# A change to a kernel

A Trainium2 kernel in raw Bass. Each change is traced through the code before it is run; then its result is given, and at the end why.

## The kernel

This version passes the check below. Parts that the changes do not touch are left out, as marked.

~~~python
from contextlib import ExitStack
import numpy as np
import concourse.bass as bass
from concourse import mybir
ALU = mybir.AluOpType
ACT = mybir.ActivationFunctionType
AX = mybir.AxisListType
F32 = mybir.dt.float32
F32R = mybir.dt.float32r
class Parts:
    pass
def memory_map():
# ... lines 13 to 61 left out
def layer0(nc, ctx, banks, at, after, x, xT, wqT, wkT, wvT, woT, lng, lnb, window, rowscale, cosT, sinT, avg8, ident, x1):
    B, L, E = x.shape
    H, HD = 8, E // 8
    QC = 512
    KT = L // 128
    PHASES = 4 * B
# ... lines 68 to 71 left out
    ABS = 5
# ... lines 73 to 76 left out
    def has_gn(P):
        return P % 4 == 1 and P // 4 + 1 < B
# ... lines 79 to 88 left out
    def units_done(P):
        return max(unit_of[KT * P + s] for s in range(KT)) + 1 if P >= 0 else 0
    def has_q(P):
        return P + 1 < PHASES
    def has_kv(P):
        return P // 2 + 1 < 2 * B
    def outs(P):
        b = P // 4 - 1
        if b < 0:
            return []
        if P >= PHASES - 2:
            return [(b, 1, 0), (b, 1, 1)] if P == PHASES - 2 else []
        return [(b, P % 4 // 2, P % 2)]
    a_tasks = ["gn1", "gn2", "k"]
# ... lines 103 to 119 stand in the diff
    def prep_q(P):
        return 2 * P
    def prep_k(P):
        return 1 + 2 * P
# ... lines 124 to 130 left out
    scales = sb("rowscale", [128, 2, 4, 16])
    cos_sb, sin_sb = sb("cos", [128, 64]), sb("sin", [128, 64])
    wqhi, wqlo, wkhi, wklo = (sb(n, [128, 2, E], F32R) for n in ("wqhi", "wqlo", "wkhi", "wklo"))
    wq_in, wk_in, wv, wo = (sb(n, [128, 2, E]) for n in ("wq_in", "wk_in", "wv", "wo"))
    avg, idn = sb("avg8", [128, 128]), sb("ident", [128, 128])
    ones = sb("ones", [128, HD])
    lngb = sb("lngb", [128, 2])
    raw, xn = sb("raw", [128, 2, L]), sb("xn", [128, 2, L])
    xhi, xlo = sb("xhi", [128, 2, L], F32R), sb("xlo", [128, 2, L], F32R)
    t1, t2 = ([sb(n + w, [128, QC]) for w in ("", "k")] for n in ("t1", "t2"))
# ... lines 141 to 146 left out
    tA, tB = sb("tA", [128, 4, 128]), sb("tB", [128, 4, 128])
    z, z1, sq = sb("z", [128, 2, L]), sb("z1", [128, QC]), sb("sq", [128, 4, 128])
    gneg, gshift = sb("gneg", [128, 2]), sb("gshift", [128, 2])
    xo = [sb(f"xo{n}", [128, 2, E]) for n in range(2)]
    stats, mv = sb("stats", [128, 2, 2, 6]), sb("mv", [128, 2, 2])
    dmean, gvar, grstd = (sb(n, [128, 2]) for n in ("dmean", "gvar", "grstd"))
    mhalf = sb("mhalf", [128, 16])
    nsum, dent, var, fac = (sb(n, [128, 16]) for n in ("nsum", "den_t", "var", "fac"))
    sc, nd, ab = banks
    num, den, pA, pB = nd[:, 0, :], nd[:, 1, :], ab[:, 0, :], ab[:, 1, :]
# ... lines 157 to 161 left out
    def sems(names):
        return (sem(n) for n in names.split())
    weights_in, tables_in, consts, made, x_in, window_in = sems("weights_in tables_in consts made x_in window_in")
    waited = after.waited
    stats_done, agg_done, gmean_ready, gvar_ready = sems("stats_done agg_done gmean_ready gvar_ready")
    geps_ready, grstd_ready, xn_ready = sems("geps_ready grstd_ready xn_ready")
    scores_ready, prod_ready, abs_ready, av_done, den_done = sems("scores_ready prod_ready abs_ready av_done den_done")
    pair_added = sem("pair_added")
    dma_added = {kt: sem(f"dma_added{kt}") for kt in by_dma(0)}
    a_ready, b_ready = sems("a_ready b_ready")
    shuffled, rot_ready, sum_ready = sems("shuffled rot_ready sum_ready")
# ... lines 173 to 179 stand in the diff
    first_xn, first_made, first_taken, first_shuffled = sems("first_xn first_made first_taken first_shuffled")
    first_sine, first_cos, first_sum, first_hi, first_lo = sems("first_sine first_cos first_sum first_hi first_lo")
    xo_in = [sem(f"xo_in{n}") for n in range(2)]
    xo_out = [sem(f"xo_out{n}") for n in range(2)]
# ... lines 184 to 186 left out
    def turn(table, c):
        whole = table[:]
        return bass.AP(whole.tensor, whole.offset + CROWS * c, [whole.ap[0], [1, CROWS], [1, 32]])
    def rows(tile):
        return tile.rearrange("p (i j) -> p i j", j=32)
    def heads_out(b, g, c):
        return z1[:] if (g, c, b % 2) == (0, 1, 1) else z[:, g, QC * c:QC * c + QC]
    def prepared(n):
        if n % 2 == 0:
            c = (n // 2 + 1) % 2
            return qhi[c][:], qlo[c][:]
# ... lines 198 to 205 stand in the diff
            k, cut = n // 2, slice(QC * (n % 2), QC * (n % 2) + QC)
            sp.dma_start(raw[:, k, cut], xT[0, 128 * k:128 * k + 128, cut]).then_inc(raw_in[n], 16)
        for dst, src in ((avg[:], avg8), (wk_in[:], wkT.rearrange("(k p) n -> p k n", p=128)),
# ... lines 209 to 211 left out
        for dst, src in ((sin_sb[:], sinT), (cos_sb[:], cosT), (scales[:], rowscale)):
            sp.dma_start(dst, src).then_inc(tables_in, 16)
        for dst, src in ((win[:, 0:H // 2], window[:, 0:H // 2]), (idn[:], ident),
                         (lngb[:, 0:1], lng), (lngb[:, 1:2], lnb),
# ... lines 216 to 219 left out
        def load_x(b, c, half):
            if b or c:
                sp.wait_ge(xo_out[half], 16 * (2 * b + c))
# ... lines 223 to 228 left out
        for P in range(PHASES):
# ... lines 230 to 259 left out
    def tensor(pe):
        pe.wait_ge(made, NMADE)
        def a_free(task):
            before = a_tasks[a_order[task] - 1]
            if before == "k":
                pe.wait_ge(first_cos, K0 + 1)
# ... lines 266 to 291 stand in the diff
                    mm = nc.tensor.matmul(to[:], w[:, k, 128 * g:128 * g + 128], x[:, k, QC * c:QC * c + QC],
                                          start=(k == 0 and n == 0), stop=(k == 1 and n == 2))
            if 1 in parts:
                mm.then_inc(done, 1)
        def project_whole(w, g, c, parts, to=pA, done=a_ready):
            for k in parts:
                mm = nc.tensor.matmul(to[:], w[:, k, 128 * g:128 * g + 128], xn[:, k, QC * c:QC * c + QC],
                                      start=(k == 0), stop=(k == 1))
            if 1 in parts:
                mm.then_inc(done, 1)
        def project_v(g, half, parts, to=pA, done=a_ready):
            for t in range(2 * parts[0], 2 * parts[-1] + 2):
                tok = QC * half + 128 * t
                for k in range(2):
                    mm = nc.tensor.matmul(to[:, 128 * t:128 * t + 128], xn[:, k, tok:tok + 128],
# ... lines 307 to 335 stand in the diff
                pe.wait_ge(z_ready, 4 * b + 3 + c)
            for t in parts:
                tok = 256 * half + 128 * t
                for g in range(2):
                    mm = nc.tensor.matmul(pB[:, 256 * t:256 * t + 256], heads_out(b, g, c)[:, tok:tok + 128], wo[:, g, :],
                                          start=(g == 0), stop=(g == 1))
            if 1 in parts:
                mm.then_inc(b_ready, 1)
        def scores(S):
            P, kt = S // KT, S % KT
# ... lines 346 to 350 left out
            elif kt == 0:
                pe.wait_ge(lo_ready, prep_q(P - 1) + 1)
            elif kt == 4 and c == 0:
                pe.wait_ge(lo_ready, prep_k(P - 1) + 1)
            halves = ((khi, qhi), (klo, qhi), (khi, qlo))
            def products(h, n):
                k, q = halves[n]
                rows = slice(32 * h, 32 * h + 32)
# ... lines 359 to 375 left out
        def weighted(S):
            P, kt = S // KT, S % KT
            if P % 2 == 0 and kt % 4 == 0:
                pe.wait_ge(v_ready, 2 * (P // 2) + kt // 4 + 1)
            if kt == 0 and P > 0:
                pe.wait_ge(n_taken, P)
            pe.wait_ge(prod_ready, 2 * S + 2)
            for h in range(4):
                mm = nc.tensor.matmul(num[32 * h:32 * h + 32, :], vsb[P // 2 % 2][:, kt, 32 * h:32 * h + 32],
                                      prod[2 * (S % 2) + h // 2][:, h % 2, :], start=(kt == 0), stop=(kt == KT - 1))
            mm.then_inc(av_done, 1)
        def sums(steps):
# ... lines 388 to 394 stand in the diff
                pe.wait_ge(dma_added[steps[0] % KT], 16 * (P + 1))
            elif len(steps) == 2:
                pe.wait_ge(pair_added, 2 * pair_of[steps[0]] + 2)
            else:
                pe.wait_ge(abs_ready, 2 * steps[0] + 2)
            for h in range(4):
                mm = nc.tensor.matmul(den[32 * h:32 * h + 32, :], ones[:], absp[steps[-1] % ABS][h // 2][:, h % 2, :],
                                      start=first, stop=(n + 1 == units_done(P)))
            mm.then_inc(den_done, 1)
        def busy(count, to=sc[1][:, 0, :]):
            for n in range(count):
                nc.tensor.matmul(to, prod[3][:, 1, 0:128], prod[3][:, 1, :], start=True, stop=True)
# ... lines 407 to 418 left out
        pe.wait_ge(wv_centred, 2)
# ... lines 420 to 424 left out
        busy(1, den)
        pe.wait_ge(consts, 16 * NCONST)
        def side_tasks(P, kt, part):
            b, p = P // 4, P % 4
            G, half = P // 2 + 1, P % 2
            if kt == 0 and has_q(P):
                if part == 0:
                    a_free(("q", P))
                if P == 0:
                    project_whole(wq_in, 0, 1, (part,))
                else:
                    if P == 1 and part == 0:
# ... lines 437 to 474 stand in the diff
                    scores(S + 1)
                side_tasks(S // KT, S % KT, part)
                after.early_tensor(pe, PHASES - S // KT, S % KT, part)
            weighted(S)
            for steps in units_at[S]:
                sums(steps)
        for S in range(KT * PHASES, KT * PHASES + 2):
            for steps in units_at[S]:
# ... lines 483 to 513 stand in the diff
            w0 = 32 * (CROWS * c - 4 * kt + ROWS - 4)
            dve.wait_ge(scores_ready, 2 * S + j + 1)
            if S >= 2:
                dve.wait_ge(av_done, S - 1)
                dve.wait_ge(abs_ready, 2 * (S - 2) + j + 1)
            nc.vector.tensor_tensor(prod[2 * (S % 2) + j][:], sc[j][:], win[:, 4 * g + 2 * j:4 * g + 2 * j + 2, w0:w0 + QC],
                                    ALU.mult).then_inc(prod_ready, 1)
        wv_heads = wv[:].rearrange("p k (h d) -> p (k h) d", d=32)
        def value_sums():
            dve.wait_ge(weights_in, 16 * NWEIGHTS)
            nc.vector.tensor_reduce(nsum[:], wv_heads, AX.X, ALU.add).then_inc(wv_centred, 1)
        def centre_values():
# ... lines 526 to 537 stand in the diff
                                    ALU.add).then_inc(var_ready, 1)
        def statistics(b, quarters):
            if 0 in quarters and b > 0:
                dve.wait_ge(x_in, 16 * b)
            for n in quarters:
                k, s = n // 2, n % 2
# ... lines 544 to 566 stand in the diff
        def add_residual(b, c, half):
            dve.wait_ge(b_ready, b_order["o", b, c, half] + 1)
            dve.wait_ge(xo_in[half], 16 * (2 * b + c + 1))
            nc.vector.tensor_tensor(xo[half][:].rearrange("p t e -> p (t e)"), pB[:], xo[half][:].rearrange("p t e -> p (t e)"),
                                    ALU.add).then_inc(o_added, 1)
        def first_normalise():
            dve.wait_ge(grstd_ready, 1)
            dve.wait_ge(gmean_ready, 1)
            for c in range(2):
                for k in range(2):
                    nc.vector.tensor_scalar(xn[:, k, QC * c:QC * c + QC], raw[:, k, QC * c:QC * c + QC], gneg[:, k:k + 1],
                                            grstd[:, k:k + 1], ALU.add, ALU.mult).then_inc(first_xn, 1)
        def first_shuffle(n):
            source, ready, count = ((pA, a_ready, 3), (pB, first_made, 1), (first_t1[K1], first_taken, 1))[n]
            dve.wait_ge(ready, count)
            dve.sem_inc(waited, 1)
            nc.vector.stream_shuffle(first_t2[n], source[:], [i ^ 1 for i in range(32)]).then_inc(first_shuffled, 1)
        def first_rotate(n):
            nc.vector.tensor_tensor(rows(first_t1[n]), rows((pA, pB)[n][:]), turn(cos_sb, 0), ALU.mult).then_inc(first_cos, 1)
            dve.wait_ge(first_shuffled, n + 1)
            nc.vector.tensor_tensor(rows(first_t2[n]), rows(first_t2[n]), turn(sin_sb, 0), ALU.mult).then_inc(first_sine, 1)
            dve.wait_ge(first_sine, n + 1)
            dve.wait_ge(first_cos, n + 1)
            nc.vector.tensor_tensor(first_t1[n], first_t1[n], first_t2[n], ALU.add).then_inc(first_sum, 1)
            dve.wait_ge(first_sum, n + 1)
            nc.vector.tensor_copy(first_high[n], first_t1[n]).then_inc(first_hi, 1)
        def first_rest(n):
            dve.wait_ge(first_hi, n + 1)
# ... lines 595 to 601 stand in the diff
        centre_values()
        dve.wait_ge(tables_in, 16 * NTABLES)
        first_shuffle(K0)
# ... lines 605 to 611 left out
        for S in range(KT * PHASES):
            P, kt = S // KT, S % KT
            b, p = P // 4, P % 4
            stats_next = b + 1 < B
            if S == 2 * KT:
# ... lines 617 to 655 stand in the diff
                add_residual(B - 1, 1, 1)
        r.vector_tail = tail
    def scalar(act):
        def high(n):
            act.wait_ge(sum_ready, n + 1)
            nc.scalar.activation(prepared(n)[0], t1[n % 2][:], ACT.Copy).then_inc(hi_ready, 1)
        def v_take(a, g, half):
            act.wait_ge(a_ready, a + 1)
            nc.scalar.activation(vsb[g][:, 4 * half:4 * half + 4, :].rearrange("p t c -> p (t c)"), pA[:],
                                 ACT.Copy).then_inc(v_ready, 1)
        def absolute(S, j):
            act.wait_ge(prod_ready, 2 * S + j + 1)
            before = S - ABS
            if before >= 0:
                if before in dma_steps:
                    act.wait_ge(dma_added[before % KT], 16 * (before // KT + 1))
                elif before in pair_steps:
                    act.wait_ge(pair_added, 2 * pair_of[before] + j + 1)
# ... lines 674 to 690 stand in the diff
            for k in range(2):
                nc.scalar.activation(xn[:, k, cut], raw[:, k, cut], ACT.Identity, bias=gshift[:, k:k + 1],
                                     scale=grstd[:, k:k + 1]).then_inc(xn_ready, 1)
        def x_high(b, half, k):
            act.wait_ge(xn_ready, 4 * (b - 1) + 2 * half + k + 1)
            cut = slice(QC * half, QC * half + QC)
# ... lines 697 to 704 stand in the diff
            nc.scalar.activation(first_t1[K1], den[:], ACT.Copy).then_inc(first_taken, 1)
        def first_v(half):
            act.wait_ge(first_made, 3 + half)
            nc.scalar.activation(vsb[0][:, 4 * half:4 * half + 4, :].rearrange("p t c -> p (t c)"), (num, pB)[half][:],
                                 ACT.Copy).then_inc(v_ready, 1)
        def first_x_high(n):
# ... lines 711 to 713 left out
            nc.scalar.activation(xhi[:, k, cut], xn[:, k, cut], ACT.Copy).then_inc(high_made, 1)
        act.wait_ge(weights_in, 16 * NWEIGHTS)
        nc.scalar.activation(wk_in[:], wk_in[:], ACT.Copy, scale=SCALING).then_inc(high_made, 1)
        nc.scalar.activation(wqhi[:], wq_in[:], ACT.Copy).then_inc(high_made, 1)
        act.wait_ge(high_made, 1)
        nc.scalar.activation(wkhi[:], wk_in[:], ACT.Copy).then_inc(high_made, 1)
# ... lines 720 to 724 left out
        nc.scalar.activation(first_high[K1], first_t1[K1], ACT.Copy).then_inc(first_hi, 1)
        first_v(1)
        act.wait_ge(consts, 16 * NCONST)
# ... lines 728 to 749 stand in the diff
                if (p, kt) == (1, 6):
                    normalise(b + 1, 0)
# ... lines 752 to 756 left out
                    normalise(b + 1, 1)
                if (p, kt) in ((2, 6), (2, 7)):
# ... lines 759 to 771 stand in the diff
    def gpsimd(pool):
        nc.gpsimd.memset(ones[:], 1.0).then_inc(made, 1)
# ... lines 774 to 776 left out
        def rotate(n, c):
            pool.wait_ge(shuffled, n + 1)
            nc.gpsimd.tensor_tensor(rows(t2[n % 2][:]), rows(t2[n % 2][:]), turn(sin_sb, c), ALU.mult).then_inc(rot_ready, 1)
        def rotated(n):
            pool.wait_ge(cos_ready, n + 1)
            pool.wait_ge(rot_ready, n + 1)
            nc.gpsimd.tensor_tensor(t1[n % 2][:], t1[n % 2][:], t2[n % 2][:], ALU.add).then_inc(sum_ready, 1)
        def low(n):
            pool.wait_ge(hi_ready, n + 1)
            high, low = prepared(n)
            nc.gpsimd.tensor_tensor(low, t1[n % 2][:], high.bitcast(F32), ALU.subtract).then_inc(lo_ready, 1)
# ... lines 788 to 799 left out
        def add_pair(S, j):
            pool.wait_ge(abs_ready, 2 * (S + 1) + j + 1)
            nc.gpsimd.tensor_tensor(absp[(S + 1) % ABS][j][:], absp[(S + 1) % ABS][j][:], absp[S % ABS][j][:],
                                    ALU.add).then_inc(pair_added, 1)
        def dma_pair(S):
            pool.wait_ge(abs_ready, 2 * (S + 1) + 2)
            pool.dma_start(absw[(S + 1) % ABS][:].rearrange("p j s q -> p (j s q)"),
                           absw[S % ABS][:].rearrange("p j s q -> p (j s q)"), accum_op=ALU.add).then_inc(dma_added[S % KT], 16)
        def pair(P, kt):
            if kt in by_dma(P):
                dma_pair(KT * P + kt)
            elif kt in by_pool(P):
                add_pair(KT * P + kt, 0)
                add_pair(KT * P + kt, 1)
        def scale_heads(P):
            pool.wait_ge(den_ready, P + 1)
            nc.gpsimd.tensor_tensor(fac[:], dent[:], dent[:], ALU.mult).then_inc(fac_step, 1)
            pool.wait_ge(fac_step, 4 * P + 1)
            nc.gpsimd.tensor_tensor(fac[:], fac[:], scales[:, 1, P % 4, :], ALU.mult).then_inc(fac_step, 1)
            pool.wait_ge(fac_step, 4 * P + 2)
            pool.wait_ge(var_ready, P + 1)
            nc.gpsimd.tensor_tensor(fac[:], fac[:], var[:], ALU.add).then_inc(fac_step, 1)
# ... lines 822 to 828 stand in the diff
        group_rstd(0)
        pool.wait_ge(tables_in, 16 * NTABLES)
        pool.wait_ge(first_shuffled, K1 + 1)
        nc.gpsimd.tensor_tensor(rows(first_t2[K1]), rows(first_t2[K1]), turn(sin_sb, 1), ALU.mult).then_inc(first_sine, 1)
        nc.gpsimd.tensor_tensor(rows(first_t1[K1]), rows(first_t1[K1]), turn(cos_sb, 1), ALU.mult).then_inc(first_cos, 1)
        pool.wait_ge(first_sine, K1 + 1)
        pool.wait_ge(first_cos, K1 + 1)
        nc.gpsimd.tensor_tensor(first_t1[K1], first_t1[K1], first_t2[K1], ALU.add).then_inc(first_sum, 1)
        pool.wait_ge(first_hi, K1 + 1)
        nc.gpsimd.tensor_tensor(first_low[K1], first_t1[K1], first_high[K1].bitcast(F32), ALU.subtract).then_inc(first_lo, 1)
        x_low(0, 0)
# ... lines 840 to 846 stand in the diff
            if P == 1:
                weights_low()
# ... lines 849 to 852 left out
            if P > 0 and has_kv(P - 1):
                low(prep_k(P - 1))
            pair(P, 0)
            if has_q(P):
                rotate(prep_q(P), (P + 1) % 2)
# ... lines 858 to 873 left out
def layer1_attention(nc, ctx, banks, at, x1, wqT, wkT, wv, causal, rows, t2T):
    B, L, E = x1.shape
# ... lines 876 to 896 left out
    def before(name, b, first, last, counts):
# ... lines 898 to 917 left out
    wq_in, wk_in, wv_in = (sb(n, [128, 2, E]) for n in ("wq_in", "wk_in", "wv_in"))
# ... lines 919 to 941 left out
    head_made, head_hi, head_lo = sem("head_made"), sem("head_hi"), sem("head_lo")
    a.head_lo = head_lo
# ... lines 944 to 959 left out
        for half in range(2):
# ... lines 961 to 1002 left out
    def early_tensor(pe, left, kt, part):
        def head_transposes(n):
            name = T_TASKS[n]
            k, h = int(name[1]), int(name[2])
            for t in range(4):
                mm = nc.tensor.transpose(head_bank[1 + n][:, 128 * t:128 * t + 128], xn[:, 4 * h + t, 128 * k:128 * k + 128],
                                         a.r.idn[:])
            mm.then_inc(head_made, 1)
# ... lines 1011 to 1017 stand in the diff
            if part == 1:
                mm.then_inc(head_made, 1)
# ... lines 1020 to 1029 stand in the diff
            head_transposes(2)
        if left == 1 and kt == 7 and part == 1:
            pe.wait_ge(head_lo, 4)
            head_transposes(3)
    def tensor(pe):
        idn = a.r.idn
# ... lines 1036 to 1043 left out
        def begin(name, b, first):
            n = place(name)
            if earlier(name, b, first) > 0:
                pe.wait_ge(ring_read[n], earlier(name, b, first))
# ... lines 1048 to 1054 stand in the diff
        def xn_transposes(b, first, count):
            pe.wait_ge(xn_ready, count)
            for name in T_TASKS:
                bk, k, h = begin(name, b, first), int(name[1]), int(name[2])
                for t in range(4):
                    mm = nc.tensor.transpose(bk[:, 128 * t:128 * t + 128], xn[:, 4 * h + t, 128 * k:128 * k + 128],
                                             idn[:])
                mm.then_inc(ring_ready, 1)
        def t2_transposes(count, befores):
            for n, before_ in befores:
                if n == 0:
                    pe.wait_ge(out_ready, NT * count)
# ... lines 1067 to 1072 left out
        def xn_whole(b, first, h):
            for k in range(2):
                name = f"T{k}{h}"
                after = {"T00": "V0", "T10": "V1", "T01": "Q01", "T11": "Q11"}[name]
                assert place(after) == place(name)
                pe.wait_ge(ring_read[place(name)], earlier(after, b, first))
        def body(b, first, last):
# ... lines 1080 to 1082 left out
            for point, name in enumerate(qv_tasks(first)):
# ... lines 1084 to 1086 left out
                if name[0] == "Q":
                    j, h = int(name[1]), int(name[2])
                    tok = slice(512 * h, 512 * h + 512)
# ... lines 1090 to 1092 left out
                else:
                    n = int(name[1])
                    for t in range(2):
                        tok = slice(256 * n + 128 * t, 256 * n + 128 * t + 128)
# ... lines 1097 to 1103 left out
            for i in range(NT + 2):
                if i < NT:
# ... lines 1106 to 1108 left out
                    for c0 in range(0, 128 * (t + 1), 512):
                        c1 = min(c0 + 512, 128 * (t + 1))
                        for k in range(2):
                            tok = slice(128 * t, 128 * t + 128)
# ... lines 1113 to 1167 left out
    def ln1_apply(act, b, tiles):
        if 0 in tiles:
            act.wait_ge(rstd1_ready, 3 * (b + 1))
        for t in tiles:
            ins = nc.scalar.activation(xn[:, t, :], xa[:, t, :], ACT.Identity, bias=shift1[:, t:t + 1],
                                       scale=rstd1[:, t:t + 1])
# ... lines 1174 to 1194 left out
    def scalar(act):
        def ln2_apply(b, tiles, done):
# ... lines 1197 to 1199 left out
            for t in tiles:
                ins = nc.scalar.activation(xn2[:, t, :], t2s[:, t, :], ACT.Identity, bias=shift2[:, t:t + 1],
                                           scale=rstd2[:, t:t + 1])
# ... lines 1203 to 1217 left out
        def body(b, first, last):
# ... lines 1219 to 1224 left out
            for i in range(NT + 1):
# ... lines 1226 to 1231 left out
                if i < NT:
                    t = ORDER[i]
                    act.wait_ge(max_ready, NT * b + i + 1)
                    nc.scalar.activation(prob[i % 2][:, 0:128 * (t + 1)], sc[i % 2][:, 0:128 * (t + 1)], ACT.Exp,
                                         bias=nmax[:, t:t + 1], accum_out=rsum[:, t:t + 1]).then_inc(prob_ready, 1)
# ... lines 1237 to 1360 left out
    def rstd(pool, ready, eps, out, done, count, mv, shift, cut=slice(0, NT)):
# ... lines 1362 to 1405 left out
def layer1_experts(nc, ctx, banks, at, a, wr, br, w1, w2, wo, bo, bn, routerD, rows, t2T, out):
    B, D, L = t2T.shape
    NE = w1.shape[0]
    NT = L // 128
    CH = 512
# ... lines 1411 to 1427 left out
    scale, xnorm = sb("scale", [128, 2, CH]), sb("xnorm", [128, 2, CH])
# ... lines 1429 to 1431 left out
    bias = [sb(f"bias{c}", [128, 2, CH]) for c in range(2)]
# ... lines 1433 to 1440 left out
    feat, t2s, xt2, idn = a.feat, a.t2s, a.xt2, a.r.idn
# ... lines 1442 to 1444 left out
    py = [nd, ab]
# ... lines 1446 to 1678 left out
    def relu2(act, b, u):
        n = u % NE
        for m in range(2):
# ... lines 1682 to 1685 left out
            nc.scalar.activation(r2(b, u)[:, m, :], p2[m], ACT.Relu, bias=bn_[1][1][:, m, n:n + 1],
                                 scale=rs[1][:, m, n:n + 1]).then_inc(r2_ready, 1)
# ... lines 1688 to 1922 left out
def program(nc, I, out):
    B, L, E = I["x"].shape
    x1 = nc.dram_tensor("x1_scratch", (B, L, E), F32, kind="Internal").ap()
    t2T = nc.dram_tensor("t2T_scratch", (B, E, L), F32, kind="Internal").ap()
    rows = nc.dram_tensor("rows_scratch", (B, 2, L), F32, kind="Internal").ap()
    router = nc.dram_tensor("router_scratch", (I["wr"].shape[1], L), F32, kind="Internal").ap()
    with ExitStack() as ctx:
        def at(name, shape, dt):
            return nc.alloc_sbuf_tensor_at(name, shape, dt, offset=PLACES[name])
        def bank(name):
# ... lines 1933 to 1967 left out
def shape_constants(H=8, R=32):
    gamma = 1.0 - 2.0 ** (-2.0 - 5.0 * np.arange(H) / H)
    i = np.arange(R)
    factor = 1 / np.sqrt((gamma[:, None, None] ** np.abs(i[:, None] - i[None, :])).sum(-1))
# ... lines 1972 to 1979 stand in the diff
    sine = np.sin(turn)
    sine[0::2] *= -1
    tri = np.arange(128)
    out = {
        "window": window.reshape(128, H, -1), "rowscale": rowscale, "cosT": np.tile(np.cos(turn), (4, 1)),
        "sinT": np.tile(sine, (4, 1)), "avg8": np.kron(np.eye(16), np.full((8, 8), 1 / 8)), "ident": np.eye(128),
        "causal": np.where(tri[None, :] > tri[:, None], -3e38, 0.0),
    }
    return {k: np.ascontiguousarray(v, dtype=np.float32) for k, v in out.items()}
# ... lines 1989 to 1992 left out
    B, N1, N2, E = a["x"].shape
# ... lines 1994 to 2013 left out
~~~

## The check

Each version is built for the chip and then run in the instruction-level simulator with its race detector on. The run must end, and the outputs must be finite and agree with the reference within bounds. A version can fail by a data race, a semaphore race, a deadlock, NaN or inf, wrong values, a read of memory that it has not written, or a refusal by the build. The simulator fills memory that was never written with NaN and refuses most reads of bytes that still belong to an earlier tile.

## Change 1, to the kernel above

~~~diff
--- before.py
+++ after.py
@@ -103,17 +103,12 @@
     b_tasks = []
     for P in range(PHASES):
         a_tasks += [("q", P)] if has_q(P) else []
-        a_tasks += [("gn1", P)] if has_gn(P) else []
-        a_tasks += [("dT", P - 1)] if P else []
-        a_tasks += [("k", P)] if has_kv(P) else []
         a_tasks += [("gn2", P)] if has_gn(P) else []
         a_tasks += [("v", P)] if has_kv(P) else []
-        b_tasks += [("nT", P - 1)] if P else []
+        b_tasks += [("gn1", P)] if has_gn(P) else []
+        b_tasks += [("k", P)] if has_kv(P) else []
         b_tasks += [("o", *o) for o in outs(P)]
-        b_tasks += [("zT", P - 1)] if P else []
-    a_tasks += [("dT", PHASES - 1)]
-    b_tasks += [("nT", PHASES - 1), ("o", B - 1, 0, 0), ("o", B - 1, 0, 1), ("zT", PHASES - 1), ("o", B - 1, 1, 0),
-                ("o", B - 1, 1, 1)]
+    b_tasks += [("o", B - 1, c, half) for c in range(2) for half in range(2)]
     a_order = {t: n for n, t in enumerate(a_tasks)}
     b_order = {t: n for n, t in enumerate(b_tasks)}
     o_order = {t[1:]: n for n, t in enumerate(t for t in b_tasks if t[0] == "o")}
@@ -173,7 +168,7 @@
     high_made, xlo_ready, w_lo = sems("high_made xlo_ready w_lo")
     cos_ready = sem("cos_ready")
     hi_ready, lo_ready, v_ready = sems("hi_ready lo_ready v_ready")
-    n_taken, d_taken, wv_centred, heads_taken = sems("n_taken d_taken wv_centred heads_taken")
+    n_taken, d_turned, wv_centred, z_turned = sems("n_taken d_turned wv_centred z_turned")
     sq_ready, den_scaled, den_ready, var_ready, fac_step = sems("sq_ready den_scaled den_ready var_ready fac_step")
     on_ready, z_ready, o_added = sems("on_ready z_ready o_added")
     raw_in = [sem(f"raw_in{n}") for n in range(4)]
@@ -198,8 +193,8 @@
         P = n // 2
         g, part = (P // 2 + 1) % 2, slice(QC * (P % 2), QC * (P % 2) + QC)
         return khi[g][:, part], klo[g][:, part]
-    r.xo_out, r.prod_ready, r.n_taken, r.d_taken, r.den_done = xo_out, prod_ready, n_taken, d_taken, den_done
-    r.den_ready, r.o_added, r.heads_taken, r.idn = den_ready, o_added, heads_taken, idn
+    r.xo_out, r.prod_ready, r.n_taken, r.cos_ready, r.den_done = xo_out, prod_ready, n_taken, cos_ready, den_done
+    r.den_ready, r.o_added, r.idn, r.last_q = den_ready, o_added, idn, prep_q(PHASES - 2)
     r.PHASES, r.STEPS, r.UNITS, r.OUTS = PHASES, KT * PHASES, len(units), len(o_order)
     def sync(sp):
         for n in range(4):
@@ -266,26 +261,22 @@
             elif before[0] == "q":
                 pe.wait_ge(shuffled, prep_q(before[1]) + 1)
                 pe.wait_ge(cos_ready, prep_q(before[1]) + 1)
+            elif before[0] == "v":
+                pe.wait_ge(v_ready, 3 + before[1])
+            else:
+                pe.wait_ge(geps_ready, before[1] // 4 + 2)
+        def b_free(task):
+            n = b_order[task]
+            before = b_tasks[n - 1] if n else None
+            if before is None:
+                pe.wait_ge(v_ready, 2)
+            elif before[0] == "o":
+                pe.wait_ge(o_added, o_order[before[1:]] + 1)
             elif before[0] == "k":
                 pe.wait_ge(shuffled, prep_k(before[1]) + 1)
                 pe.wait_ge(cos_ready, prep_k(before[1]) + 1)
-            elif before[0] == "v":
-                pe.wait_ge(v_ready, 3 + before[1])
-            elif before[0] == "gn1":
+            else:
                 pe.wait_ge(gvar_ready, before[1] // 4 + 2)
-            elif before[0] == "gn2":
-                pe.wait_ge(geps_ready, before[1] // 4 + 2)
-            else:
-                pe.wait_ge(den_ready, before[1] + 1)
-        def b_free(task):
-            n = b_order[task]
-            if n == 0:
-                return
-            before = b_tasks[n - 1]
-            if before[0] == "o":
-                pe.wait_ge(o_added, o_order[before[1:]] + 1)
-            else:
-                pe.wait_ge(heads_taken if before[0] == "nT" else z_ready, before[1] + 1)
         def project(high, low, g, c, parts, to=pA, done=a_ready):
             for k in parts:
                 for n, (w, x) in enumerate(((high, xhi), (low, xhi), (high, xlo))):
@@ -307,29 +298,9 @@
                                           wv[:, k, 128 * g:128 * g + 128], start=(k == 0), stop=(k == 1))
             if 1 in parts:
                 mm.then_inc(done, 1)
-        def group_sums(rhs, sem_, count):
+        def group_sums(rhs, sem_, count, to=pA, done=a_ready):
             pe.wait_ge(sem_, count)
-            nc.tensor.matmul(pA[:, 0:2], avg[:], rhs, start=True, stop=True).then_inc(a_ready, 1)
-        def transpose_n(P):
-            b_free(("nT", P))
-            pe.wait_ge(n_taken, P + 1)
-            for t in range(4):
-                mm = nc.tensor.transpose(pB[:, 128 * t:128 * t + 128], tA[:, t, :], idn[:])
-            mm.then_inc(b_ready, 1)
-        def transpose_d(P):
-            a_free(("dT", P))
-            pe.wait_ge(d_taken, P + 1)
-            for t in range(4):
-                mm = nc.tensor.transpose(pA[:, 128 * t:128 * t + 128], tB[:, t, :], idn[:])
-            mm.then_inc(a_ready, 1)
-        def transpose_z(P):
-            b_free(("zT", P))
-            if P == PHASES - 2:
-                pe.wait_ge(after.head_lo, 3)
-            pe.wait_ge(on_ready, P + 1)
-            for t in range(4):
-                mm = nc.tensor.transpose(pB[:, 128 * t:128 * t + 128], tA[:, t, :], idn[:])
-            mm.then_inc(b_ready, 1)
+            nc.tensor.matmul(to[:, 0:2], avg[:], rhs, start=True, stop=True).then_inc(done, 1)
         def out_proj(b, c, half, parts):
             if 0 in parts:
                 b_free(("o", b, c, half))
@@ -388,7 +359,7 @@
             P, n = steps[0] // KT, unit_of[steps[0]]
             first = n == 0 or n == units_done(P - 1)
             if first and P > 0:
-                pe.wait_ge(d_taken, P)
+                pe.wait_ge(den_ready, P)
             if n == 0:
                 pe.wait_ge(first_taken, 1)
             if steps[0] in dma_steps:
@@ -437,38 +408,29 @@
                         pe.wait_ge(w_lo, 2)
                         pe.wait_ge(xlo_ready, 4)
                     project(wqhi, wqlo, (P + 1) // 2 % 2, (P + 1) % 2, (part,))
-            if kt == 1 and part == 0 and P > 0:
-                transpose_n(P - 1)
-            if kt == 2 and part == 1 and P > 0:
-                transpose_d(P - 1)
-            if kt == 3 and has_kv(P):
+            if kt == 1 and part == 1 and has_gn(P):
+                b_free(("gn1", P))
+                group_sums(mv[:, :, 0], agg_done, b + 2, pB, b_ready)
+            if kt == 2 and has_kv(P):
                 if part == 0:
-                    a_free(("k", P))
+                    b_free(("k", P))
                     if G >= 2:
                         pe.wait_ge(xlo_ready, 4 * (G // 2) + 2 + 2 * half)
                 if P == 0:
-                    project_whole(wk_in, 1, 0, (part,))
+                    project_whole(wk_in, 1, 0, (part,), pB, b_ready)
                 else:
-                    project(wkhi, wklo, G % 2, half, (part,))
-            if kt == 1 and part == 1 and has_gn(P):
-                a_free(("gn1", P))
-                group_sums(mv[:, :, 0], agg_done, b + 2)
-            if kt == 4 and outs(P):
-                if len(outs(P)) == 1:
-                    out_proj(*outs(P)[0], (part,))
-                elif part == 0:
-                    out_proj(*outs(P)[0], (0, 1))
-            if kt == 4 and part == 1 and has_gn(P):
+                    project(wkhi, wklo, G % 2, half, (part,), pB, b_ready)
+            if kt == 2 and part == 1 and has_gn(P):
                 a_free(("gn2", P))
                 group_sums(gvar[:], gvar_ready, b + 2)
-            if kt == 6 and len(outs(P)) == 2:
-                out_proj(*outs(P)[1], (part,))
-            if kt in (5, 6) and part == 0 and has_kv(P):
-                if kt == 5:
+            if kt in (3, 4) and part == 0 and has_kv(P):
+                if kt == 3:
                     a_free(("v", P))
-                project_v(G % 2, half, (kt - 5,))
-            if kt == 7 and part == 0 and P > 0:
-                transpose_z(P - 1)
+                project_v(G % 2, half, (kt - 3,))
+            if kt in (2, 3) and part == 0 and len(outs(P)) == 2:
+                out_proj(*outs(P)[0], (kt - 2,))
+            if kt in (6, 7) and part == 0 and outs(P):
+                out_proj(*outs(P)[-1], (kt - 6,))
         for S in range(KT * PHASES):
             for part in range(2):
                 if S + 1 < KT * PHASES and part == 0:
@@ -483,31 +445,24 @@
                 sums(steps)
         last = PHASES - 1
         def tail(point):
-            if point == 0:
-                transpose_n(last)
-            if point == 1:
-                pe.wait_ge(after.head_lo, 5)
-                transpose_d(last)
             if point == 2:
                 out_proj(B - 1, 0, 0, (0, 1))
             if point == 4:
                 out_proj(B - 1, 0, 1, (0, 1))
-            if point == 6:
-                transpose_z(last)
             if point == 8:
                 out_proj(B - 1, 1, 0, (0, 1))
             if point == 9:
                 out_proj(B - 1, 1, 1, (0, 1))
         r.tensor_tail = tail
     def vector(dve):
-        def shuffle(n, a):
+        def shuffle(n, ready, count):
             if n > 1:
                 dve.wait_ge(lo_ready, n - 1)
-            dve.wait_ge(a_ready, a + 1)
+            dve.wait_ge(ready, count + 1)
             dve.sem_inc(waited, 1)
-            nc.vector.stream_shuffle(t2[n % 2][:], pA[:], [i ^ 1 for i in range(32)]).then_inc(shuffled, 1)
+            nc.vector.stream_shuffle(t2[n % 2][:], (pA, pB)[n % 2][:], [i ^ 1 for i in range(32)]).then_inc(shuffled, 1)
         def cosine(n, c):
-            nc.vector.tensor_tensor(rows(t1[n % 2][:]), rows(pA[:]), turn(cos_sb, c), ALU.mult).then_inc(cos_ready, 1)
+            nc.vector.tensor_tensor(rows(t1[n % 2][:]), rows((pA, pB)[n % 2][:]), turn(cos_sb, c), ALU.mult).then_inc(cos_ready, 1)
         def products(S, j):
             P, kt = S // KT, S % KT
             g, c = P // 2 % 2, P % 2
@@ -526,12 +481,25 @@
             dve.wait_ge(wv_centred, 1)
             nc.vector.scalar_tensor_tensor(wv_heads, nsum[:].unsqueeze(2).to_broadcast([128, 16, 32]), -1.0 / HD, wv_heads,
                                            ALU.mult, ALU.add).then_inc(wv_centred, 1)
-        nT_A = pA[:].rearrange("p (m d) -> p m d", d=32)
+        def turn_num(P):
+            if P > 0:
+                dve.wait_ge(z_turned, P)
+            dve.wait_ge(av_done, KT * (P + 1))
+            nc.vector.transpose(tA[:].rearrange("p t c -> p (t c)"), num[:]).then_inc(n_taken, 1)
+        def turn_den(P):
+            dve.wait_ge(den_done, units_done(P))
+            nc.vector.transpose(den[:], den[:]).then_inc(d_turned, 1)
+        den_of = den[:].rearrange("p (m d) -> p m d", d=32)[:, :, 0]
         def clip_den(P):
-            dve.wait_ge(a_ready, a_order["dT", P] + 1)
-            nc.vector.tensor_tensor(nT_A[:, :, 0], nT_A[:, :, 0], scales[:, 0, P % 4, :], ALU.mult).then_inc(den_scaled, 1)
+            dve.wait_ge(d_turned, P + 1)
+            nc.vector.tensor_tensor(den_of, den_of, scales[:, 0, P % 4, :], ALU.mult).then_inc(den_scaled, 1)
             dve.wait_ge(den_scaled, P + 1)
-            nc.vector.tensor_scalar(dent[:], nT_A[:, :, 0], 1.0, 50000.0, ALU.max, ALU.min).then_inc(den_ready, 1)
+            nc.vector.tensor_scalar(dent[:], den_of, 1.0, 50000.0, ALU.max, ALU.min).then_inc(den_ready, 1)
+        def turn_back(P):
+            dve.wait_ge(on_ready, P + 1)
+            if P > 0:
+                dve.wait_ge(z_ready, P)
+            nc.vector.transpose(tB[:].rearrange("p t c -> p (t c)"), tA[:].rearrange("p t c -> p (t c)")).then_inc(z_turned, 1)
         def variance(P):
             dve.wait_ge(sq_ready, P + 1)
             nc.vector.tensor_reduce(var[:], sq[:].rearrange("p t (h d) -> p (t h) d", d=32), AX.X,
@@ -544,23 +512,21 @@
                 if b == 0:
                     dve.wait_ge(raw_in[n], 16)
                 nc.vector.bn_stats(stats[:, k, s, :], raw[:, k, 512 * s:512 * s + 512]).then_inc(stats_done, 1)
-        def statistics_at(b):
-            return (0, 6, 7) if b > 0 else (5, 6, 7)
         def aggregate(b):
             dve.wait_ge(stats_done, 4 * (b + 1))
             dve.sem_inc(waited, 1)
             for k in range(2):
                 ins = nc.vector.bn_aggr(mv[:, k, :], stats[:, k, :, :].rearrange("p s f -> p (s f)"))
             ins.then_inc(agg_done, 1)
-        def group_mean(b, a):
-            dve.wait_ge(a_ready, a + 1)
-            nc.vector.tensor_scalar(gneg[:], pA[:, 0:2], -1.0, None, ALU.mult).then_inc(gmean_ready, 1)
-            nc.vector.tensor_tensor(dmean[:], mv[:, :, 0], pA[:, 0:2], ALU.subtract).then_inc(gmean_ready, 1)
-            nc.vector.tensor_tensor(pA[:, 2:4], mv[:, :, 0], pA[:, 0:2], ALU.subtract).then_inc(gmean_ready, 1)
+        def group_mean(b, bank, ready, count):
+            dve.wait_ge(ready, count + 1)
+            nc.vector.tensor_scalar(gneg[:], bank[:, 0:2], -1.0, None, ALU.mult).then_inc(gmean_ready, 1)
+            nc.vector.tensor_tensor(dmean[:], mv[:, :, 0], bank[:, 0:2], ALU.subtract).then_inc(gmean_ready, 1)
+            nc.vector.tensor_tensor(bank[:, 2:4], mv[:, :, 0], bank[:, 0:2], ALU.subtract).then_inc(gmean_ready, 1)
             dve.wait_ge(gmean_ready, 4 * b + 3)
-            nc.vector.tensor_tensor(pA[:, 4:6], dmean[:], pA[:, 2:4], ALU.mult).then_inc(gmean_ready, 1)
+            nc.vector.tensor_tensor(bank[:, 4:6], dmean[:], bank[:, 2:4], ALU.mult).then_inc(gmean_ready, 1)
             dve.wait_ge(gmean_ready, 4 * b + 4)
-            nc.vector.tensor_tensor(gvar[:], mv[:, :, 1], pA[:, 4:6], ALU.add).then_inc(gvar_ready, 1)
+            nc.vector.tensor_tensor(gvar[:], mv[:, :, 1], bank[:, 4:6], ALU.add).then_inc(gvar_ready, 1)
         def group_var(b, a):
             dve.wait_ge(a_ready, a + 1)
             nc.vector.tensor_scalar(dmean[:], pA[:, 0:2], GN_EPS, None, ALU.add).then_inc(geps_ready, 1)
@@ -595,7 +561,7 @@
             nc.vector.tensor_tensor(first_low[n], first_t1[n], first_high[n].bitcast(F32), ALU.subtract).then_inc(first_lo, 1)
         statistics(0, range(4))
         aggregate(0)
-        group_mean(0, 0)
+        group_mean(0, pA, a_ready, 0)
         group_var(0, 1)
         value_sums()
         first_normalise()
@@ -617,39 +583,52 @@
                 dve.wait_ge(window_in, 16)
             products(S, 0)
             products(S, 1)
+            if kt == 0 and P > 0:
+                turn_num(P - 1)
+                if outs(P - 1):
+                    add_residual(*outs(P - 1)[-1])
             if kt == 1 and has_q(P):
-                shuffle(prep_q(P), a_order["q", P])
-            if kt == (1 if has_gn(P) else 2) and has_q(P):
+                shuffle(prep_q(P), a_ready, a_order["q", P])
+            if kt == 2 and has_q(P):
                 cosine(prep_q(P), (P + 1) % 2)
             if kt == 2 and has_gn(P):
-                group_mean(b + 1, a_order["gn1", P])
+                group_mean(b + 1, pB, b_ready, b_order["gn1", P])
+            if kt == 3 and has_gn(P):
+                group_var(b + 1, a_order["gn2", P])
             if kt == 3 and P > 0:
+                turn_den(P - 1)
+            if kt == 4 and P > 0:
                 clip_den(P - 1)
                 variance(P - 1)
-            if kt == 4 and has_kv(P):
-                shuffle(prep_k(P), a_order["k", P])
+            if kt == 4 and len(outs(P)) == 2:
+                add_residual(*outs(P)[0])
+            if kt == 5 and has_kv(P):
+                shuffle(prep_k(P), b_ready, b_order["k", P])
+            if kt == 6 and has_kv(P):
                 cosine(prep_k(P), P % 2)
-            if kt == 5 and outs(P):
-                add_residual(*outs(P)[0])
-            if kt == 5 and has_gn(P):
-                group_var(b + 1, a_order["gn2", P])
-            if kt == 7 and len(outs(P)) == 2:
-                add_residual(*outs(P)[1])
-            if kt in statistics_at(b) and p == 0 and stats_next:
-                statistics(b + 1, (statistics_at(b).index(kt),))
+            if kt == 7 and P > 0:
+                turn_back(P - 1)
+            if stats_next and p == 0 and b == 0 and kt in (4, 5, 6, 7):
+                statistics(1, (kt - 4,))
+            if stats_next and p == 0 and b > 0 and kt in (2, 6, 7):
+                statistics(b + 1, ((2, 6, 7).index(kt) + 1,))
+            if p == 3 and kt == 6 and b + 2 < B:
+                statistics(b + 2, (0,))
             if kt == 0 and p == 1 and stats_next:
-                statistics(b + 1, (3,))
                 aggregate(b + 1)
             after.early_vector(dve, PHASES - P, kt)
         last = PHASES - 1
+        turn_num(last)
+        turn_den(last)
+        clip_den(last)
         def tail(point):
-            if point == 1:
-                clip_den(last)
             if point == 2:
                 add_residual(B - 1, 0, 0)
                 variance(last)
             if point == 4:
                 add_residual(B - 1, 0, 1)
+            if point == 6:
+                turn_back(last)
             if point == 8:
                 add_residual(B - 1, 1, 0)
             if point == 9:
@@ -674,17 +653,9 @@
                 else:
                     act.wait_ge(den_done, unit_of[before] + 1)
             nc.scalar.activation(absp[S % ABS][j][:], prod[2 * (S % 2) + j][:], ACT.Abs).then_inc(abs_ready, 1)
-        def take_num(P):
-            act.wait_ge(av_done, KT * (P + 1))
-            nc.scalar.activation(tA[:].rearrange("p t c -> p (t c)"), num[:], ACT.Copy).then_inc(n_taken, 1)
-        def take_den(P):
-            act.wait_ge(den_done, units_done(P))
-            nc.scalar.activation(tB[:].rearrange("p t c -> p (t c)"), den[:], ACT.Copy).then_inc(d_taken, 1)
         def squares(P):
-            act.wait_ge(b_ready, b_order["nT", P] + 1)
-            nc.scalar.activation(sq[:].rearrange("p t c -> p (t c)"), pB[:], ACT.Square, scale=HD ** -0.5).then_inc(sq_ready, 1)
-        def take_heads(P):
-            nc.scalar.activation(tA[:].rearrange("p t c -> p (t c)"), pB[:], ACT.Copy).then_inc(heads_taken, 1)
+            act.wait_ge(n_taken, P + 1)
+            nc.scalar.activation(sq[:], tA[:], ACT.Square, scale=HD ** -0.5).then_inc(sq_ready, 1)
         def normalise(b, half):
             act.wait_ge(grstd_ready, 2 * (b + 1))
             cut = slice(QC * half, QC * half + QC)
@@ -697,8 +668,10 @@
             nc.scalar.activation(xhi[:, k, cut], xn[:, k, cut], ACT.Copy).then_inc(high_made, 1)
         def gelu(P):
             g, c = P // 2 % 2, P % 2
-            act.wait_ge(b_ready, b_order["zT", P] + 1)
-            nc.scalar.activation(heads_out(P // 4, g, c), pB[:], ACT.Gelu, bias=lngb[:, 1:2],
+            act.wait_ge(z_turned, P + 1)
+            if P >= 4:
+                act.wait_ge(b_ready, b_order["o", P // 4 - 1, c, 1] + 1)
+            nc.scalar.activation(heads_out(P // 4, g, c), tB[:].rearrange("p t c -> p (t c)"), ACT.Gelu, bias=lngb[:, 1:2],
                                  scale=lngb[:, 0:1]).then_inc(z_ready, 1)
         def first_take():
             act.wait_ge(first_made, 2)
@@ -728,22 +701,16 @@
         for S in range(KT * PHASES):
             P, kt = S // KT, S % KT
             b, p = P // 4, P % 4
-            if kt == 3 and P > 0:
-                take_heads(P - 1)
             absolute(S, 0)
-            if kt == 0 and P > 0:
-                take_num(P - 1)
-            if kt == 2 and P > 0:
-                take_den(P - 1)
-            if kt == 7 and has_kv(P):
+            if kt == 5 and has_kv(P):
                 v_take(a_order["v", P], (P // 2 + 1) % 2, P % 2)
             absolute(S, 1)
             if kt == 0 and P > 1:
                 gelu(P - 2)
+            if kt == 1 and P > 0:
+                squares(P - 1)
             if kt == 1 and P > 0 and has_kv(P - 1):
                 high(prep_k(P - 1))
-            if kt == 2 and P > 0:
-                squares(P - 1)
             if kt == 3 and has_q(P):
                 high(prep_q(P))
             if b + 1 < B:
@@ -759,13 +726,10 @@
                     x_high(b + 1, 1, kt - 6)
             after.early_scalar(act, PHASES - P, kt)
         last = PHASES - 1
-        take_num(last)
         gelu(last - 1)
-        take_den(last)
         def tail(point):
             if point == 1:
                 squares(last)
-                take_heads(last)
             if point == 6:
                 gelu(last)
         r.scalar_tail = tail
@@ -822,7 +786,6 @@
             pool.wait_ge(fac_step, 4 * P + 3)
             nc.gpsimd.tensor_tensor(fac[:], fac[:], mhalf[:], ALU.pow).then_inc(fac_step, 1)
             pool.wait_ge(fac_step, 4 * P + 4)
-            pool.wait_ge(heads_taken, P + 1)
             tv = tA[:].rearrange("p t (h d) -> p (t h) d", d=32)
             nc.gpsimd.tensor_tensor(tv, tv, fac[:].unsqueeze(2).to_broadcast([128, 16, 32]),
                                     ALU.mult).then_inc(on_ready, 1)
@@ -840,7 +803,7 @@
         x_low(0, 1)
         def weights_low():
             pool.wait_ge(high_made, NHIGH)
-            pool.wait_ge(a_ready, a_order["k", 0] + 1)
+            pool.wait_ge(b_ready, b_order["k", 0] + 1)
             nc.gpsimd.tensor_tensor(wqlo[:], wq_in[:], wqhi[:].bitcast(F32), ALU.subtract).then_inc(w_lo, 1)
             nc.gpsimd.tensor_tensor(wklo[:], wk_in[:], wkhi[:].bitcast(F32), ALU.subtract).then_inc(w_lo, 1)
         for P in range(PHASES):
@@ -1011,7 +974,7 @@
         if left == 2 and kt == 4:
             if part == 0:
                 pe.wait_ge(wqk_in, 16 * 2)
-                pe.wait_ge(a.r.den_ready, a.r.PHASES - 2)
+                pe.wait_ge(a.r.cos_ready, a.r.last_q + 1)
             for k in range(2):
                 mm = nc.tensor.matmul(bankA[:, E * part:E * part + E], wq_in[:, k, 128 * part:128 * part + 128], wk_in[:, k, :],
                                       start=(k == 0), stop=(k == 1))
@@ -1020,10 +983,9 @@
         if left == 1 and kt == 3 and part == 0:
             pe.wait_ge(xn_ready, 1)
             pe.wait_ge(head_lo, 1)
-            pe.wait_ge(a.r.den_ready, a.r.PHASES - 1)
             head_transposes(0)
         if left == 1 and kt == 4 and part == 0:
-            pe.wait_ge(a.r.heads_taken, a.r.PHASES - 1)
+            pe.wait_ge(a.r.o_added, a.r.OUTS - 4)
             head_transposes(1)
         if left == 1 and kt == 5 and part == 0:
             pe.wait_ge(head_lo, 2)
@@ -1048,7 +1010,7 @@
             elif n == 4:
                 pe.wait_ge(a.r.n_taken, a.r.PHASES)
             elif n == 5:
-                pe.wait_ge(a.r.d_taken, a.r.PHASES)
+                pe.wait_ge(a.r.den_ready, a.r.PHASES)
             else:
                 pe.wait_ge(a.r.prod_ready, 2 * a.r.STEPS)
             return ring[n]
@@ -1972,8 +1934,9 @@
     r, j2, u = np.arange(128) // R, np.arange(128) % R, np.arange(4 - R, R)
     dist = np.abs(u[None, None, :, None] - r[:, None, None, None]) + np.abs(i[None, None, None, :] - j2[:, None, None, None])
     window = gamma[None, :, None, None] ** dist * factor[None, :, None, :]
-    tok, t, head = np.arange(128)[:, None, None], np.arange(4)[None, :, None], np.arange(4)[None, None, :]
-    scale = np.stack([factor[4 * (p // 2) + head, (512 * (p % 2) + 128 * t + tok) // R].reshape(128, 16) for p in range(4)], 1)
+    head, column = np.arange(128)[:, None] // 32, np.arange(128)[:, None] % 32
+    scale = np.stack([factor[4 * (p // 2) + head, (512 * (p % 2) + 32 * np.arange(16)[None, :] + column) // R]
+                      for p in range(4)], 1)
     rowscale = np.stack([scale, 1e-5 / scale ** 2], 1)
     angle = np.repeat(1.0 / 10000.0 ** np.linspace(0.0, 1.0, 16), 2)
     turn = np.arange(2 * R)[None, :] * angle[:, None]
~~~

### Trace

1. Hunks in order.
- Task lists: `a_tasks` keeps q, gn2 and v; `b_tasks` gets gn1, k and o. The nT, dT and zT tasks go.
- Semaphores: `d_taken` and `heads_taken` become `d_turned` and `z_turned`. The exports in `r` change.
- PE: `a_free`, `b_free` and `group_sums` are rewritten, the three PE transposes are removed, the den guard is `den_ready`, `side_tasks` is re-timed and `tail` loses its transposes.
- DVE: `shuffle`, `cosine` and `group_mean` choose a bank. `turn_num`, in-place `turn_den` and `turn_back` are new, and residual and statistics times move.
- ACT: `take_num`, `take_den` and `take_heads` are removed. `squares` reads `tA`. `gelu` reads `tB` and gains a wait on `b_ready`.
- Pool: the `heads_taken` wait is removed, and `weights_low` waits on `b_ready`.
- Layer 1: early and ring guards now use `cos_ready`, `o_added` and `den_ready`.
- Constants: `rowscale` gets a new layout.

2. Layout. Does the block transpose agree with `rowscale`? The Trainium skill's Vector engine page says the DVE transposes independent 32×32 blocks. `num` holds head h on partitions 32h..32h+31, with 512 tokens in the free dimension. After the turn, `tA[32h+r, 32m+d]` is feature d of token 32m+r. The new scale uses `head = arange(128)//32`, `column = %32` and token `512*(p%2)+32*m+column`. Broadcasting gives [128,16], the inner stack [128,4,16], the outer one [128,2,4,16]. This equals `scales`. `den_of` takes d=0 of each block, which is valid because the `ones` stationary made every d row equal. The second transpose restores features on partitions. The layout closes.

3. `tA` reuse. `turn_num(P)` writes `tA`, `squares(P)` reads it after `n_taken`, and Pool scales it in place after `var_ready`, which follows `sq_ready`. So the removed `heads_taken` wait is covered by `pool.wait_ge(var_ready, P + 1)`. `turn_back(P)` waits `on_ready`, and the next `turn_num` waits `z_turned`. `turn_back(P)` overwrites `tB` only after `z_ready` P, the previous `gelu`. Both tiles close.

4. `den` reuse. `turn_den(P-1)` runs at kt 3, `clip_den(P-1)` at kt 4, and the first sum of phase P waits `den_ready, P`. Could the PE block on that before DVE can reach kt 4? DVE needs `scores(8P+4)`, issued in PE iteration 8P+3. A first unit in `units_at[8P+3]` or later is safe; one in `units_at[8P+2]` would block. The unit schedule is in the omitted lines 79 to 88, so nothing is concluded here.

5. `b_free`, first trips. For P=0 the first B task is k 0 (`has_gn(0)` is false), and it waits `v_ready` 2, after `first_v(1)` has read pB. For P=1 the order is gn1, then k. gn1 waits on the shuffle and cosine of k 0; k 1 waits `gvar_ready` 2, given by `group_mean(1)` at DVE kt 2. PE requests k 1 at kt 2 part 0, after `scores(S+1)` part 0 of that iteration, while DVE needs both halves of scores at kt 2 and the gn1 sums, issued in the iteration before. That wait can be met.

6. Ordinary output projections. `outs(4)` is `(0,0,0)`, issued at kt 6 and 7 of phase 4, and its `add_residual` is at phase 5 kt 0. `b_order` in phase 4 is k, o, matching the PE times 2 then 6. In phase PHASES-2 there is no k, since `has_kv` is false there (P//2+1 = 2B), so the two o tasks at kt 2,3 and 6,7 keep list order. This closes.

7. New wait in `gelu`: `if P >= 4: act.wait_ge(b_ready, b_order["o", P // 4 - 1, c, 1] + 1)`. Does the increment come early enough? ACT runs `gelu(P-2)` at kt 0 of phase P, after both halves of `absolute`.
- gelu(4): c=0, ACT phase 6. The task `(0,0,1)` is in `outs(5)`, finished at phase 5 kt 7. Fine.
- gelu(5): c=1, ACT phase 7 kt 0. The required task is `("o",0,1,1)`. If B is at least 3, PHASES is at least 12, so 7 is below PHASES-2 and `outs(7)` is `[(0,1,1)]`. PE completes it at `kt in (6, 7) and part == 0`, that is at S=63.
- gelu(6) and gelu(7): ACT phases 8 and 9, already satisfied.

8. Can PE reach S=63 with ACT held at S=56? ACT has issued `absolute(56, 0)` and `absolute(56, 1)`, so `abs_ready` stops at 114. DVE `products(58, j)` waits `abs_ready, 2*56 + j + 1`, at most 114, and passes. `products(59, 0)` waits `2*57 + 0 + 1 = 115`, which only `absolute(57, 0)` gives, and that stands behind `gelu(5)` on the in-order ACT queue. `prod_ready` therefore stops at 118. PE `weighted(59)` waits `2*59 + 2 = 120` and stops, before S=63. An unmet den wait could only stop it earlier.

9. Could another B task push `b_ready` to the threshold? The threshold is the index of `("o",0,1,1)` plus one. `b_ready` is raised once per B task in list order, and the task before it is k 7 in phase 7. Neither k 7 nor anything earlier can reach the count. The ring ACT → DVE → PE → ACT is closed on every schedule.

10. Is B at least 3? `B` comes from `x.shape`, whose value is not printed. With B=2, phase 6 holds both `(0,1,0)` and `(0,1,1)`, and gelu(5) in phase 7 would pass. The code does carry evidence of more batches. `heads_out` alternates to `z1` for `(0, 1, b odd)`, which matters exactly when gelu(5) must write while `(0,1,1)` still reads the old heads in phase 7. The passing `statistics_at(b)` has a branch for b > 0 with a further batch to come, and the new code tests `b + 2 < B`. All of this is idle for B=2. So B≥3 is strongly indicated, and for gelu(5) the wait guards a buffer that is not even the one being read, since `z1` is written.

11. Remaining places. DVE reading and writing PSUM in fp32 is legal by the Trainium skill's PSUM page. Whether an in-place block transpose has a further restriction, the Trainium skill does not say. For the tail, `turn_num(last)`, `turn_den(last)` and `clip_den(last)` wait on finished PE work, and the ring guard for slot 5 waits `den_ready` PHASES. `n_taken` is now the DVE read of `num`, which still covers slot 4.

12. Ranking. The first fault met is the ACT wait at gelu(5), with increments available only at the end of the same phase. For B≥3 it is certain on every schedule. The den schedule of step 4 is undecided, but would give the same kind of failure. No layout or buffer fault was found. The forecast is a deadlock in phase 7, with the residual doubt resting on the unprinted value of B.

Verdict before the run: it deadlocks (chance of passing: 14 in 100).

### Result

The version deadlocked.

~~~text
DeadlockException: Deadlock detected!
simulate(): machine quiescent with 32 timeline(s) still parked — deadlock:
  core 0 I-16716: parked on SemWait { wait: SyncWait { sync_type: semaphore, id: 159, ant_name: Some("l0_abs_ready"), wait_mode: sem_ge_imm, wait_value: Some(115), wait_reg: None }, receive_overhead_ns: 7 }
  core 0 I-2211: parked on SemWait { wait: SyncWait { sync_type: semaphore, id: 158, ant_name: Some("l0_prod_ready"), wait_mode: sem_ge_imm, wait_value: Some(119), wait_reg: None }, receive_overhead_ns: 29 }
  core 0 I-23243: parked on SemWait { wait: SyncWait { sync_type: semaphore, id: 166, ant_name: Some("l0_b_ready"), wait_mode: sem_ge_imm, wait_value: Some(14), wait_reg: None }, receive_overhead_ns: 8 }
~~~

## Trying a fix

Steps 7 to 10 found it. The ACT wait for `l0_b_ready` 14 is `gelu(5)` asking for `("o", 0, 1, 1)`; DVE `products(59, 0)` wants `l0_abs_ready` 115, and PE, likely in `scores(60)`, wants `l0_prod_ready` 119. For slot (0, 1), `heads_out` alternates, so its last reader is two batches back.

~~~diff
--- before.py
+++ after.py
@@ -670,6 +670,7 @@
             g, c = P // 2 % 2, P % 2
             act.wait_ge(z_turned, P + 1)
-            if P >= 4:
-                act.wait_ge(b_ready, b_order["o", P // 4 - 1, c, 1] + 1)
+            before = P // 4 - (2 if P % 4 == 1 else 1)
+            if before >= 0:
+                act.wait_ge(b_ready, b_order["o", before, c, 1] + 1)
             nc.scalar.activation(heads_out(P // 4, g, c), tB[:].rearrange("p t c -> p (t c)"), ACT.Gelu, bias=lngb[:, 1:2],
                                  scale=lngb[:, 0:1]).then_inc(z_ready, 1)
~~~

`gelu(5)` writes the unused `z1` and needs no wait; later `P % 4 == 1` turns wait for a projection that is two batches old. The other slots keep their guard, whose projection ends in an earlier phase. No buffer loses its read-before-write order. The remaining risk is a second fault in later batches or the handover to layer 1, where `head_lo` waits were removed and some guards are left out. Chance of passing: 82 in 100.

The patched version passed the check.

The run confirms that the narrowed wait removes the cycle and that no second fault shows in the simulator; the patched version was not run on a chip. The patch cures the fault: each slot of `heads_out` still waits for its own last reader. It gives up nothing of the change. Placing the 119 wait in `scores(60)` rests on left-out lines.

## Why change 1 failed

The rule comes from the code: a reuse wait has to cover the last reader of the buffer being written, and the increment it names must not need instructions behind the wait on the same queue. Naming a later event than that reader is safe only where the event can still come. Before the change, `gelu` waited for `zT`, which stands after the projections in `b_tasks`, and `z1` covered the one still to come. The skill calls ScalarE strict FIFO, so a chip would hang too (not run).

The trace in hindsight. Steps 7 and 8 decided it, with 115 and 118 recounted correctly. Step 8's "PE `weighted(59)` waits `2*59 + 2 = 120` and stops" is likely false: the message prints a wait of 119, which likely belongs to `scores(60)`, issued before `weighted(59)`. Its guard was left out.

The printed 14 settles the doubt of step 10: the index 13 of `("o", 0, 1, 1)` needs gn1 in phase 5, so B is at least 3. That step's "All of this is idle for B=2" was too strong: `heads_out` returns `z1[:]` for b=1 with B=2 as well, so that line alone did not show a third batch.

Step 4 rested on the left-out unit schedule; the patched version has the same den wait and ran, so it does not block there. Step 11's in-place transpose also passed the simulator, which settles nothing for a chip.

To carry over. When a buffer-reuse wait is added on an in-order queue, find which buffer the write really hits and who last read it. Then check that the awaited increment does not depend on instructions behind the wait, above all where double buffering lets the write run a batch ahead.
